# A change to a kernel

A Trainium2 kernel in Tile for eight cores. Each change is traced through the code before it is run; then its result is given, and at the end why.

## The inputs

From the reference program:

~~~python
kernel_name = 'mk_xattn_ffn_d1_seqx_r4_9a0e3e'
~~~

The reference program's inputs, by name, type and shape, before any split over the cores:

~~~text
x: bfloat16 [1, 2048, 256]
ctx_512: bfloat16 [1, 1601, 128]
L0_xattn_Wq: bfloat16 [256, 256]
L0_xattn_Wkv: bfloat16 [512, 128]
L0_xattn_Wo: bfloat16 [256, 256]
L0_ffn_kernel_router_DE: bfloat16 [256, 8]
L0_ffn_kernel_gating_EDF: bfloat16 [8, 256, 512]
L0_ffn_kernel_up_EDF: bfloat16 [8, 256, 512]
L0_ffn_kernel_down_EFD: bfloat16 [8, 512, 256]
~~~

## The kernel

This version passes the check below.

~~~python
import contextlib
import numpy as np
import concourse.bass as bass
from concourse import mybir
from concourse.masks import make_identity
from concourse.kernels.custom_comms.mesh import tile_mesh_allgather_device
F32 = mybir.dt.float32
BF = mybir.dt.bfloat16
ACT = mybir.ActivationFunctionType
ALU = mybir.AluOpType
T = 256
QB = 64
NB = T // QB
S = 1601
NJ = 12
E = 8
FF = 512
def input_shard_spec():
    return {"x": (None, ("core_a", "core_b", "hbm"), None)}
def _consts():
    c = np.zeros((128, 436), np.float32)
    p = np.arange(128)
    c[:, 0] = (p // 16) % 2 == 0
    c[:, 1] = (p // 16) % 2 == 1
    for h in range(8):
        c[:, 2 + h] = p // 16 == h
        c[:, 18 + 8 + h] = p // 16 == h
    for h in range(16):
        c[h, 34 + h % 2] = 1.0
        a = 164 + (h // 2) * 34 + (h % 2) * 17
        c[h, a:a + 17] = 1.0
    c[:, 36:164] = np.eye(128)
    return c
class _Buf:
    def __init__(self, pool):
        self.pool, self.users, self.left, self.t = pool, [], 0, None
class _Op:
    def __init__(self, eng, dur, fn, deps, p, acq, use, t):
        self.eng, self.dur, self.fn, self.p, self.acq, self.use, self.t = eng, dur, fn, p, acq, use, t
        self.deps = [d for d in deps if d is not None]
        self.outs, self.n, self.ready, self.end = [], len(self.deps), t, None
class _Sched:
    LAT = {("PE", "PE"): 0, ("DVE", "DVE"): 127, ("ACT", "ACT"): 30}
    def __init__(self, caps):
        self.caps, self.ops = dict(caps), []
    def op(self, eng, dur, fn, *deps, p=0.0, acq=None, use=(), t=0):
        o = _Op(eng, dur, fn, deps, p, acq, list(use), t)
        for d in o.deps:
            d.outs.append(o)
        for bf in o.use + ([acq] if acq else []):
            bf.users.append(o)
            bf.left += 1
        self.ops.append(o)
        return o
    def run(self):
        free = dict.fromkeys(("PE", "ACT", "DVE", "POOL"), 0)
        wait = {e: [o for o in self.ops if o.eng == e and o.n == 0] for e in free}
        now, running, order, todo = 0, [], [], len(self.ops)
        while todo or running:
            for e in free:
                if free[e] > now:
                    continue
                best = None
                for o in wait[e]:
                    if o.ready <= now and (o.acq is None or self.caps[o.acq.pool] > 0):
                        if best is None or o.p < best.p:
                            best = o
                if best is None:
                    continue
                wait[e].remove(best)
                if best.acq is not None:
                    self.caps[best.acq.pool] -= 1
                d = best.dur * (1.6 if e == "PE" and now < 7000 else 1)
                best.end = free[e] = now + d
                running.append(best)
                order.append(best)
                todo -= 1
            nxt = [o.end for o in running] + [o.ready for e in free for o in wait[e] if o.ready > now]
            assert nxt, "no operation can start"
            now = min(nxt)
            for o in [o for o in running if o.end <= now]:
                running.remove(o)
                for bf in o.use + ([o.acq] if o.acq else []):
                    bf.left -= 1
                    if bf.left == 0:
                        self.caps[bf.pool] += 1
                for c in o.outs:
                    c.n -= 1
                    c.ready = max(c.ready, o.end + self.LAT.get((o.eng, c.eng), 100))
                    if c.n == 0:
                        wait[c.eng].append(c)
        return order
def kernel(tc, ins, outs):
    nc = tc.nc
    x_d = ins["x"][0]
    z_d = ins["ctx_512"][0]
    wq_d, wkv_d, wo_d = ins["L0_xattn_Wq"], ins["L0_xattn_Wkv"], ins["L0_xattn_Wo"]
    wr_d = ins["L0_ffn_kernel_router_DE"]
    wg_d, wu_d, wd_d = (ins["L0_ffn_kernel_gating_EDF"], ins["L0_ffn_kernel_up_EDF"],
                        ins["L0_ffn_kernel_down_EFD"])
    out_d = outs[0][0]
    const_d = nc.inline_tensor(_consts(), name="kconsts")
    with contextlib.ExitStack() as st:
        cp = st.enter_context(tc.sbuf_pool(name="cp", bufs=1))
        wk = st.enter_context(tc.sbuf_pool(name="wk", bufs=2))
        ptp = st.enter_context(tc.sbuf_pool(name="ptp", bufs=12))
        ps_s = st.enter_context(tc.psum_pool(name="ps_s", bufs=2))
        ps_o = st.enter_context(tc.psum_pool(name="ps_o", bufs=1))
        ps_g = st.enter_context(tc.psum_pool(name="ps_g", bufs=2))
        ps_d = st.enter_context(tc.psum_pool(name="ps_d", bufs=1))
        ET = mybir.EngineType
        ordered = st.enter_context(contextlib.ExitStack())
        ordered.enter_context(tc.manual_schedule(engines={ET.PE, ET.Activation, ET.DVE}))
        sch = _Sched({"s": 2, "g": 2, "o": 1, "d": 1, "pt": 11})
        cur = [sch]
        def op(*a, **k):
            return cur[0].op(*a, **k)
        cst = cp.tile([128, 436], F32, name="cst")
        x_sb = cp.tile([128, 2, 256], BF, name="x_sb")
        z_sb = cp.tile([128, 13, 128], BF, name="z_sb")
        z64 = cp.tile([128, 128], BF, name="z64")
        wkv_sb = cp.tile([128, 4, 128], BF, name="wkv_sb")
        wq_sb = cp.tile([128, 2, 256], BF, name="wq_sb")
        wo_sb = cp.tile([128, 2, 256], BF, name="wo_sb")
        xr = x_d.rearrange("(t p) d -> p t d", p=128)
        wkvr = wkv_d.rearrange("(o p) l -> p o l", p=128)
        nc.sync.dma_start(out=x_sb[:, 0], in_=xr[:, 0])
        nc.scalar.dma_start(out=wkv_sb[:, 0], in_=wkvr[:, 0])
        nc.sync.dma_start(out=z_sb[:, 0:4, :], in_=z_d[0:512, :].rearrange("(p j) l -> p j l", p=128))
        nc.scalar.dma_start(out=wq_sb[:], in_=wq_d.rearrange("(o p) i -> p o i", p=128))
        nc.sync.dma_start(out=cst[:, 0:36], in_=const_d[:, 0:36])
        nc.sync.dma_start(out=z_sb[:, 4:12, :], in_=z_d[512:1536, :].rearrange("(p j) l -> p j l", p=128))
        nc.sync.dma_start(out=wkv_sb[:, 1:4], in_=wkvr[:, 1:4])
        nc.sync.dma_start(out=x_sb[:, 1], in_=xr[:, 1])
        nc.sync.dma_start(out=z64[0:64, :], in_=z_d[1536:1600, :])
        nc.sync.dma_start(out=z64[64:128, :], in_=z_d[1536:1600, :])
        nc.sync.dma_start(out=z_sb[0:1, 12, :], in_=z_d[1600:1601, :])
        nc.sync.dma_start(out=cst[:, 36:436], in_=const_d[:, 36:436])
        nc.sync.dma_start(out=wo_sb[:], in_=wo_d.rearrange("(o p) i -> p o i", p=128))
        x_res = cp.tile([64, NB, 256], BF, name="x_res")
        nc.sync.dma_start(out=x_res[:], in_=x_d.rearrange("(b p) d -> p b d", p=64))
        wr_b = cp.tile([128, 2, 8], BF, name="wr_b")
        nc.sync.dma_start(out=wr_b[:], in_=wr_d.rearrange("(k p) e -> p k e", p=128))
        wg = cp.tile([128, E, 2, FF], BF, name="wg")
        wu = cp.tile([128, E, 2, FF], BF, name="wu")
        wd = cp.tile([128, E, 4, 256], BF, name="wd")
        for e in range(E):
            nc.sync.dma_start(out=wg[:, e], in_=wg_d[e].rearrange("(k p) f -> p k f", p=128))
            nc.sync.dma_start(out=wu[:, e], in_=wu_d[e].rearrange("(k p) f -> p k f", p=128))
            nc.sync.dma_start(out=wd[:, e], in_=wd_d[e].rearrange("(f p) d -> p f d", p=128))
        vcopy = nc.vector.tensor_copy
        acopy = nc.scalar.copy
        def gbuf(shape, dt, name):
            return ps_g.tile(shape, dt, name=name, tag="g")
        def pe_evac(name, shape, dt, mm, evs, *deps, dur, p, t=0, pool="g", pe_p=None):
            bf = _Buf(pool)
            def go():
                bf.t = gbuf(shape, dt, name)
                mm(bf.t)
            m = op("PE", dur, go, *deps, p=p if pe_p is None else pe_p, acq=bf, t=t)
            return [op(e, d, (lambda f=f: f(bf.t)), m, p=pp, use=[bf]) for e, d, f, pp in evs]
        zz = cp.tile([128, 512], BF, name="zz")
        identb = cp.tile([128, 128], BF, name="identb")
        ident = cst[:, 36:164]
        nhalf = cp.tile([128, 2], F32, name="nhalf")
        onesb = cp.tile([128, 128], BF, name="onesb")
        tb = cp.tile([1, 1], F32, name="tb")
        V = cp.tile([128, NJ, 16, 17], BF, name="V")
        VL = cp.tile([128, 4, 2, 34], BF, name="VL")
        v1r = cp.tile([1, 16, 17], BF, name="v1r")
        Qp = [cp.tile([128, 2, T], BF, name=f"Qp{u}") for u in range(2)]
        Qz = [cp.tile([128, 4, 2, T], BF, name=f"Qz{u}") for u in range(2)]
        wr = cp.tile([128, 2, 8], F32, name="wr")
        o_zz = op("DVE", 280, lambda: nc.vector.memset(zz[:], 0.0), p=-9)
        op("ACT", 1400, lambda: nc.scalar.activation(tb[:], zz[0:1, 0:1], ACT.Exp), o_zz, p=-9, t=1400)
        o_id = op("POOL", 1700, lambda: make_identity(nc, identb[:]), p=-9)
        o_c = op("POOL", 170, lambda: (nc.gpsimd.memset(nhalf[:], -0.5), nc.gpsimd.memset(onesb[:], 1.0)), p=-8)
        o_qz0 = op("DVE", 1080, lambda: nc.vector.memset(Qz[0][:], 0.0), p=-8)
        def warm(n):
            dum = ps_d.tile([128, 512], F32, name="dum", tag="d")
            for _ in range(n):
                nc.tensor.matmul(dum[:], zz[:, 0:128], zz[:])
        op("PE", 1320, lambda: warm(5), o_zz, p=-9)
        xn = cp.tile([128, 2, 256], BF, name="xn")
        def ln1(t, arr, p):
            st1 = cp.tile([128, 6], F32, name=f"st1{t}")
            mv1 = cp.tile([128, 2], F32, name=f"mv1{t}")
            ve1 = cp.tile([128, 1], F32, name=f"ve1{t}")
            rs1 = cp.tile([128, 1], F32, name=f"rs1{t}")
            def f():
                nc.vector.bn_stats(st1[:], x_sb[:, t, :])
                nc.vector.bn_aggr(mv1[:], st1[:])
                nc.vector.tensor_scalar(ve1[:], mv1[:, 1:2], 1e-5, None, ALU.add)
            a = op("DVE", 740, f, p=p, t=arr)
            b = op("POOL", 505, lambda: nc.gpsimd.tensor_tensor(rs1[:], ve1[:], nhalf[:, 0:1], ALU.pow), a, o_c, p=-5)
            return op("DVE", 256, lambda: nc.vector.tensor_scalar(
                xn[:, t, :], x_sb[:, t, :], mv1[:, 0:1], rs1[:], ALU.subtract, ALU.mult), b, p=p)
        wkvT = cp.tile([128, 512], BF, name="wkvT")
        wqT = cp.tile([128, 2, 256], BF, name="wqT")
        zT = cp.tile([128, 13 * 128], BF, name="zT")
        zT1 = cp.tile([128, 1], BF, name="zT1")
        KT = [cp.tile([128, 13 * 128], BF, name=f"KT{u}") for u in range(2)]
        K1 = [cp.tile([128, 1], F32, name=f"K1{u}") for u in range(2)]
        xnT = cp.tile([128, 2, 256], BF, name="xnT")
        def tr4(src, n):
            def mm(ps):
                for i in range(n):
                    nc.tensor.transpose(ps[:, i * 128:(i + 1) * 128], src(i), identb[:])
            return mm
        def ztrans(c, eng, p, t):
            cp_ = acopy if eng == "ACT" else vcopy
            return pe_evac("pz", [128, 512], BF, tr4(lambda i: z_sb[:, 4 * c + i, :], 4),
                           [(eng, 478 if eng == "ACT" else 331, lambda ps: cp_(zT[:, c * 512:(c + 1) * 512], ps[:]), p)],
                           o_id, dur=264, p=p, t=t)[0]
        def kproj(u, c, eng, p, *deps):
            cp_ = acopy if eng == "ACT" else vcopy
            def mm(ps):
                nc.tensor.matmul(ps[:], wkvT[:, u * 128:(u + 1) * 128], zT[:, c * 512:(c + 1) * 512])
            return pe_evac("pk", [128, 512], F32, mm,
                           [(eng, 478 if eng == "ACT" else 598, lambda ps: cp_(KT[u][:, c * 512:(c + 1) * 512], ps[:]), p)],
                           *deps, dur=263, p=p)[0]
        def vproj(j0, p, *deps):
            def mm(ps):
                for i in range(2):
                    nc.tensor.matmul(ps[:, i, :], zT[:, (j0 + i) * 128:(j0 + i + 1) * 128], wkvT[:, 256:512])
            return pe_evac("pv", [128, 2, 256], F32, mm,
                           [("DVE", 598, lambda ps: vcopy(V[:, j0:j0 + 2, :, 0:16],
                                                          ps[:].rearrange("p i (h d) -> p i h d", d=16)), p)],
                           *deps, dur=263, p=p)[0]
        def xtrans(t, p, *deps):
            def mm(ps):
                for k in range(2):
                    nc.tensor.transpose(ps[:, k, :], xn[:, t, k * 128:(k + 1) * 128], identb[:])
            return pe_evac("px", [128, 2, 128], BF, mm,
                           [("DVE", 198, lambda ps: vcopy(xnT[:, :, t * 128:(t + 1) * 128], ps[:]), p)],
                           *deps, dur=132, p=p)[0]
        o_qz1 = op("POOL", 1735, lambda: nc.gpsimd.memset(Qz[1][:], 0.0), p=3)
        def qproj(u, t, p, *deps):
            ts = slice(t * 128, (t + 1) * 128)
            def mm(ps):
                for k in range(2):
                    nc.tensor.matmul(ps[:], wqT[:, k, u * 128:(u + 1) * 128], xnT[:, k, ts],
                                     start=(k == 0), stop=(k == 1))
            def ev(ps):
                for par in range(2):
                    nc.vector.tensor_scalar(Qp[u][:, par, ts], ps[:], cst[:, par:par + 1], None, ALU.mult)
            q = pe_evac("pqq", [128, 128], F32, mm, [("DVE", 516, ev, p)], *deps, dur=132, p=p)[0]
            def z():
                for g in range(4):
                    rs = slice(32 * g, 32 * g + 32)
                    nc.gpsimd.tensor_copy(Qz[u][rs, g, :, ts], Qp[u][rs, :, ts])
            return q, op("POOL", 1344, z, q, o_qz1 if u else o_qz0, p=t)
        J = -7.0
        o_xn0 = ln1(0, 2200, J)
        o_wk0 = pe_evac("pw", [128, 128], BF, tr4(lambda i: wkv_sb[:, 0, :], 1),
                        [("ACT", 158, lambda ps: acopy(wkvT[:, 0:128], ps[:]), J)], o_id, dur=66, p=J, t=2720)[0]
        o_z = [ztrans(0, "ACT", J, 3200)]
        o_xt0 = xtrans(0, J, o_xn0)
        def wq_mm(ps):
            for k in range(2):
                for o in range(2):
                    nc.tensor.transpose(ps[:, k, o * 128:(o + 1) * 128], wq_sb[:, o, k * 128:(k + 1) * 128], identb[:])
        o_wq = pe_evac("pq", [128, 2, 256], BF, wq_mm, [("DVE", 331, lambda ps: vcopy(wqT[:], ps[:]), J)],
                       o_id, dur=264, p=J, t=3650)[0]
        o_k = {(0, 0): kproj(0, 0, "ACT", J, o_wk0, o_z[0])}
        o_q = {(0, 0): qproj(0, 0, J, o_wq, o_xt0)}
        o_z.append(ztrans(1, "ACT", J + 1, 4700))
        jp = iter(range(1, 100))
        def nj():
            return 1 + next(jp) * 0.01
        o_k[0, 1] = kproj(0, 1, "DVE", J + 1, o_wk0, o_z[1])
        o_wkr = pe_evac("pwr", [128, 384], BF, tr4(lambda i: wkv_sb[:, i + 1, :], 3),
                        [("DVE", 265, lambda ps: vcopy(wkvT[:, 128:512], ps[:]), nj())], o_id, dur=198, p=nj(), t=5150)[0]
        o_z.append(ztrans(2, "DVE", nj(), 4700))
        o_k[0, 2] = kproj(0, 2, "DVE", nj(), o_wk0, o_z[2])
        o_q[1, 0] = qproj(1, 0, nj(), o_wq, o_xt0)
        o_k[1, 0] = kproj(1, 0, "DVE", nj(), o_wkr, o_z[0])
        o_v = {}
        o_v[0] = vproj(0, nj(), o_wkr, o_z[0])
        o_v[2] = vproj(2, nj(), o_wkr, o_z[0])
        o_k[1, 1] = kproj(1, 1, "DVE", nj(), o_wkr, o_z[1])
        o_v[4] = vproj(4, nj(), o_wkr, o_z[1])
        o_v[6] = vproj(6, nj(), o_wkr, o_z[1])
        o_k[1, 2] = kproj(1, 2, "DVE", nj(), o_wkr, o_z[2])
        o_v[8] = vproj(8, nj(), o_wkr, o_z[2])
        o_v[10] = vproj(10, nj(), o_wkr, o_z[2])
        o_vm = op("POOL", 848, lambda: nc.gpsimd.memset(V[:, :, :, 16:17], 1.0), p=1)
        def vlm():
            nc.gpsimd.memset(VL[:], 0.0)
            nc.gpsimd.memset(VL[0:64, :, 0, :].rearrange("p g (a c) -> p g a c", a=2)[:, :, :, 16:17], 1.0)
            nc.gpsimd.memset(VL[64:128, :, 1, :].rearrange("p g (a c) -> p g a c", a=2)[:, :, :, 16:17], 1.0)
            nc.gpsimd.memset(v1r[:], 1.0)
        o_vl = op("POOL", 600, vlm, p=2)
        o_wr = op("POOL", 136, lambda: nc.gpsimd.tensor_copy(wr[:], wr_b[:]), p=4, t=8200)
        woT = cp.tile([128, 2, 256], BF, name="woT")
        o_wo = []
        for o in range(2):
            wops = [cp.tile([128, 8, 16], BF, name=f"wop{o}{par}") for par in range(2)]
            def wcp(o=o, wops=wops):
                for par in range(2):
                    nc.gpsimd.tensor_copy(
                        wops[par][:], wo_sb[:, o, :].rearrange("p (r a d) -> p r a d", a=2, d=16)[:, :, par, :])
            c = op("POOL", 460, wcp, p=5, t=7700)
            def womm(ps, wops=wops):
                for par in range(2):
                    nc.tensor.transpose(ps[:, par, :], wops[par][:].rearrange("p r d -> p (r d)"), identb[:])
            o_wo.append(pe_evac("pw2", [128, 2, 128], BF, womm,
                                [("DVE", 198, lambda ps, o=o: vcopy(woT[:, :, o * 128:(o + 1) * 128], ps[:]), 3)],
                                c, o_id, dur=132, p=3)[0])
        V1 = cp.tile([16, 272], BF, name="V1")
        P1 = cp.tile([16, NB, 2, QB], BF, name="P1")
        kbs = [cp.tile([128, 16], BF, name=f"kb{u}") for u in range(2)]
        def lt_mm(ps):
            nc.tensor.transpose(ps[:, 0:128], z64[:], identb[:])
            nc.tensor.transpose(ps[:, 128:129], z_sb[0:1, 12, :], identb[0:1, 0:1])
        def lt_ev(ps):
            vcopy(zT[:, 1536:1664], ps[:, 0:128])
            vcopy(zT1[:], ps[:, 128:129])
        o_lt = pe_evac("pz3", [128, 256], BF, lt_mm, [("DVE", 200, lt_ev, nj())], o_id, dur=176, p=nj(), t=6300)[0]
        o_lk = []
        for u in range(2):
            def lk_mm(ps, u=u):
                nc.tensor.matmul(ps[:, 0:64], wkvT[:, u * 128:(u + 1) * 128], zT[:, 1536:1600])
                nc.tensor.matmul(ps[:, 64:65], wkvT[:, u * 128:(u + 1) * 128], zT1[:])
            def lk_ev(ps, u=u):
                vcopy(KT[u][:, 1536:1600], ps[:, 0:64])
                vcopy(K1[u][:], ps[:, 64:65])
                nc.vector.tensor_scalar(kbs[u][:], cst[:, 2 + 16 * u:18 + 16 * u], K1[u][:], None, ALU.mult)
            o_lk.append(pe_evac("pk3", [128, 65], F32, lk_mm, [("DVE", 470, lk_ev, nj())], o_lt, o_wkr, dur=70, p=nj())[0])
        def lv_mm(ps):
            nc.tensor.matmul(ps[:], zT[:, 1536:1664], wkvT[:, 256:512])
        def lv_ev(ps):
            for u in range(2):
                sl = slice(64 * u, 64 * u + 64)
                for a in range(2):
                    vcopy(VL[sl, :, u, 17 * a:17 * a + 16],
                          ps[sl, 128 * u:128 * u + 128].rearrange("p (g a d) -> p g a d", a=2, d=16)[:, :, a, :])
        o_lv = pe_evac("pv3", [128, 256], F32, lv_mm, [("DVE", 520, lv_ev, nj())], o_lt, o_wkr, o_vl, dur=131, p=nj())[0]
        o_v1r = pe_evac("pv1", [1, 256], F32, lambda ps: nc.tensor.matmul(ps[:], zT1[:], wkvT[:, 256:512]),
                        [("DVE", 390, lambda ps: vcopy(v1r[:, :, 0:16], ps[:].rearrange("p (h d) -> p h d", d=16)), nj())],
                        o_lt, o_wkr, o_vl, dur=180, p=nj())[0]
        o_v1 = pe_evac("pv1b", [16, 272], F32,
                       lambda ps: nc.tensor.matmul(ps[:], onesb[0:1, 0:16], v1r[:].rearrange("p h d -> p (h d)")),
                       [("DVE", 400, lambda ps: nc.vector.tensor_tensor(V1[:], ps[:], cst[0:16, 164:436], ALU.mult), 3)],
                       o_v1r, o_c, dur=200, p=3)[0]
        o_xt1 = xtrans(1, 3, ln1(1, 5600, 3))
        for u in range(2):
            o_q[u, 1] = qproj(u, 1, 3, o_wq, o_xt1)
        p1 = cp.tile([16, T], F32, name="p1")
        def k1_mm(ps):
            n = 0
            for u in range(2):
                for par in range(2):
                    nc.tensor.matmul(ps[:], kbs[u][:], Qp[u][:, par, :], start=(n == 0), stop=(n == 3))
                    n += 1
        o_p1e = pe_evac("ps1", [16, 256], F32, k1_mm,
                        [("ACT", 264, lambda ps: nc.scalar.activation(p1[:], ps[:], ACT.Exp, scale=0.25), 0)],
                        *o_lk, *[o_q[u, t][0] for u in range(2) for t in range(2)], dur=540, p=3)[0]
        def p1_ev():
            for par in range(2):
                nc.vector.tensor_scalar(P1[:, :, par, :], p1[:].rearrange("p (b q) -> p b q", b=NB),
                                        cst[0:16, 34 + par:35 + par], None, ALU.mult)
        o_p1 = op("DVE", 400, p1_ev, o_p1e, p=3)
        slots = [(b, s) for b in range(NB) for s in range(25)]
        banks = [(k, g) for k in range(25) for g in (0, 2, 1, 3)]
        tiles = [banks[i:i + 2] for i in range(0, 100, 2)]
        N_T = len(tiles)
        def scores(tl, mode, ps):
            for i in range(4):
                for bi, (k, g) in enumerate(tl):
                    b, s = slots[4 * k + i]
                    rows = {32: slice(32 * g, 32 * g + 32), 64: slice(64 * (g // 2), 64 * (g // 2) + 64),
                            128: slice(0, 128)}[mode]
                    r0 = rows.start
                    cols = slice(b * QB, (b + 1) * QB)
                    for u, keys, po in ([(s // 12, slice(s % 12 * 128, s % 12 * 128 + 128), 0)] if s < 24 else
                                        [(0, slice(1536, 1600), 0), (1, slice(1536, 1600), 64)]):
                        rhs = Qp[u][rows, :, cols] if mode == 32 else Qz[u][rows, g, :, cols]
                        nk = keys.stop - keys.start
                        nc.tensor.matmul(ps[po:po + nk, bi, i], KT[u][rows, keys], rhs, tile_position=(r0, po))
        o_exp, b_pt = [], []
        for ti, tl in enumerate(tiles):
            mode = 32 if ti < 4 else (128 if 13 <= ti < 22 else 64)
            bs, bp = _Buf("s"), _Buf("pt")
            deps, left = set(), 0
            for k, g in tl:
                for i in range(4):
                    b, s = slots[4 * k + i]
                    for u in ([s // 12] if s < 24 else [0, 1]):
                        q = o_q[u, b // 2]
                        deps |= {q[0] if mode == 32 else q[1], o_k[u, s % 12 // 4] if s < 24 else o_lk[u]}
                    left += s == 24
            def go(tl=tl, mode=mode, bs=bs):
                bs.t = ps_s.tile([128, 2, 4, 2, 64], F32, name="ps", tag="s")
                scores(tl, mode, bs.t)
            so = op("PE", (528 if mode == 128 else 373) + 55 * left, go, *deps, p=0 + ti * 0.001, acq=bs)
            def ex(bs=bs, bp=bp):
                bp.t = ptp.tile([128, 2, 4, 128], BF, name="ptile")
                nc.scalar.activation(bp.t[:].rearrange("p a b c -> p (a b c)"),
                                     bs.t[:].rearrange("p a b c d -> p (a b c d)"), ACT.Exp, scale=0.25)
            o_exp.append(op("ACT", 904, ex, so, p=2 + ti * 0.001, acq=bp, use=[bs]))
            b_pt.append(bp)
        o_bufs = [_Buf("o") for _ in range(NB)]
        o_av = {b: [] for b in range(NB)}
        for ti, tl in enumerate(tiles):
            per = {}
            for bi, (k, g) in enumerate(tl):
                for i in range(4):
                    b, s = slots[4 * k + i]
                    per.setdefault(b, []).append((s, g, bi, i))
            for b, items in per.items():
                deps = {o_exp[ti], o_vm}
                for s, g, bi, i in items:
                    deps.add(o_lv if s == 24 else o_v[s % 12 // 2 * 2])
                first = not o_av[b]
                def go(b=b, items=items, ti=ti, first=first):
                    if first:
                        o_bufs[b].t = ps_o.tile([128, 8, 34], F32, name="o_ps", tag="o")
                    o = o_bufs[b].t
                    for s, g, bi, i in items:
                        pslot = b_pt[ti].t[:, bi, i, :]
                        if s < 24:
                            u, j = divmod(s, 12)
                            pr = 4 * u + g
                            nc.tensor.matmul(o[:, pr, :], pslot,
                                             V[:, j, 2 * pr:2 * pr + 2, :].rearrange("p a c -> p (a c)"),
                                             start=first, stop=False, skip_group_check=True)
                            first = False
                        else:
                            nc.tensor.matmul(o[:].rearrange("p (u g) c -> p u g c", u=2)[:, :, g, :], pslot,
                                             VL[:, g, :, :], start=False, stop=False, skip_group_check=True)
                o_av[b].append(op("PE", 26 * len(items), go, *deps, *o_av[b][:1], p=20 + ti * 0.01,
                                  acq=o_bufs[b] if first else None,
                                  use=[b_pt[ti]] + ([] if first else [o_bufs[b]])))
        every = [cp.tile([64, 8, 258 if b == NB - 1 else 256], BF, name=f"every{b}") for b in range(NB)]
        rall = cp.tile([128, NB, 8], F32, name="rall")
        rcl = cp.tile([128, NB * 8], F32, name="rcl")
        rok = cp.tile([128, NB * 8], BF, name="rok")
        nok = cp.tile([64, 1], F32, name="nok")
        C = -3.0
        def chain(b, o_in=None):
            last = b == NB - 1
            t_ = {}
            def wt(name, shape, dt, bufs=2):
                if name not in t_:
                    t_[name] = wk.tile(shape, dt, name=name, bufs=bufs)
                return t_[name]
            def fin_o():
                nc.tensor.matmul(o_bufs[b].t[:].rearrange("p r c -> p (r c)"), P1[:, b].rearrange("p a q -> p (a q)"),
                                 V1[:], start=False, stop=True, skip_group_check=True)
            x = o_in or op("PE", 140, fin_o, *o_av[b], o_p1, o_v1, p=C, use=[o_bufs[b]])
            def norm():
                r, on, o = rall[:, b], wt("on", [128, 8, 16], F32), o_bufs[b].t
                for a in range(2):
                    sl = slice(64 * a, 64 * a + 64)
                    nc.vector.reciprocal(r[sl, :], o[sl, :, 17 * a + 16])
                for a in range(2):
                    sl = slice(64 * a, 64 * a + 64)
                    nc.vector.tensor_tensor(on[sl, :, :], o[sl, :, 17 * a:17 * a + 16],
                                            r[sl, :].unsqueeze(2).to_broadcast([64, 8, 16]), ALU.mult)
            x = op("DVE", 680, norm, x, p=C, use=[o_bufs[b]])
            fl = None
            if last and o_in is None:
                rf = rall[:].rearrange("p b r -> p (b r)")
                def safe():
                    nc.vector.tensor_scalar(rcl[:], rf, 1e-20, 1e20, ALU.max, ALU.min)
                    nc.vector.tensor_tensor(rok[:], rcl[:], rf, ALU.is_equal)
                fl = op("DVE", 330, safe, x, p=4)
                fl = pe_evac("pfl", [64, NB * 8], F32, lambda ps: nc.tensor.matmul(ps[:], onesb[:, 0:64], rok[:]),
                             [("DVE", 130, lambda ps: nc.vector.tensor_reduce(
                                 nok[:], ps[:], mybir.AxisListType.X, ALU.add), 1)], fl, dur=90, p=1)[0]
            def pt_mm(ps):
                nc.tensor.transpose(ps[:], t_["on"][:].rearrange("p r d -> p (r d)"), ident)
            def pt_ev(ps):
                oT = wt("oT", [128, 2, 128], BF)
                vcopy(oT[:, 0, :], ps[:])
                nc.vector.tensor_tensor(oT[:, 1, :], ps[:], oT[:, 0, :], ALU.subtract)
            x = pe_evac("pt", [128, 128], F32, pt_mm, [("DVE", 527, pt_ev, C)], x, dur=131, p=C)[0]
            def wo_mm(ps):
                n = 0
                for hl in range(2):
                    for a in range(2):
                        nc.tensor.matmul(ps[:], t_["oT"][:, hl, 64 * a:64 * a + 64], woT[:, a, :],
                                         start=(n == 0), stop=(n == 3))
                        n += 1
            def wo_ev(ps):
                x1 = wt("x1", [64, 256], F32, 4)
                st2, mv2, ve2 = wt("st2", [64, 6], F32), wt("mv2", [64, 2], F32), wt("ve2", [64, 1], F32)
                nc.vector.tensor_tensor(x1[:], ps[:], x_res[:, b, :], ALU.add)
                nc.vector.bn_stats(st2[:], x1[:])
                nc.vector.bn_aggr(mv2[:], st2[:])
                nc.vector.tensor_scalar(ve2[:], mv2[:, 1:2], 1e-5, None, ALU.add)
            x = pe_evac("pw3", [64, 256], F32, wo_mm, [("DVE", 1200, wo_ev, C)], x, *o_wo, dur=530, p=C)[0]
            x = op("POOL", 505, lambda: nc.gpsimd.tensor_tensor(
                wt("rs2", [64, 1], F32)[:], t_["ve2"][:], nhalf[0:64, 0:1], ALU.pow), x, o_c, p=C)
            x = op("DVE", 323, lambda: nc.vector.tensor_scalar(
                wt("xn2", [64, 256], F32)[:], t_["x1"][:], t_["mv2"][:, 0:1], t_["rs2"][:], ALU.subtract, ALU.mult), x, p=C)
            def px_mm(ps):
                for k in range(2):
                    nc.tensor.transpose(ps[:, k, :], t_["xn2"][:, k * 128:(k + 1) * 128], cst[0:64, 36:100])
            x, xb = pe_evac("px2", [128, 2, 64], F32, px_mm,
                            [("DVE", 198, lambda ps: vcopy(wt("xT", [128, 2, 64], F32)[:], ps[:]), C - 0.1),
                             ("DVE", 198, lambda ps: vcopy(wt("xTb", [128, 2, 64], BF, 4)[:], ps[:]), C)],
                            x, dur=132, p=C)
            def pr_mm(ps):
                for k in range(2):
                    nc.tensor.matmul(ps[:], t_["xT"][:, k, :], wr[:, k, :], start=(k == 0), stop=(k == 1))
            def r1(ps):
                nc.vector.max(wt("m8", [64, 8], F32)[:], ps[:])
                nc.vector.tensor_scalar(wt("nm", [64, 1], F32)[:], t_["m8"][:, 0:1], -0.5, None, ALU.mult)
                vcopy(wt("lg", [64, 8], F32)[:], ps[:])
            x = pe_evac("pr", [64, 8], F32, pr_mm, [("DVE", 345, r1, C)], x, o_wr, dur=250, p=C)[0]
            x = op("ACT", 130, lambda: nc.scalar.activation(
                wt("te", [64, 8], F32)[:], t_["lg"][:], ACT.Tanh, scale=0.5, bias=t_["nm"][:]), x, p=-1)
            def r2():
                td, pe, sm, p8 = (wt("td", [64, 8], F32), wt("pe", [64, 8], F32), wt("sm", [64, 1], F32),
                                  wt("p8", [64, 8], F32))
                nc.vector.tensor_scalar(td[:], t_["te"][:], -1.0, 1.0, ALU.mult, ALU.add)
                nc.vector.reciprocal(td[:], td[:])
                nc.vector.scalar_tensor_tensor(pe[:], t_["te"][:], 1.0, td[:], ALU.add, ALU.mult, accum_out=sm[:])
                nc.vector.max(p8[:], pe[:])
                nc.vector.reciprocal(sm[:], sm[:])
                nc.vector.scalar_tensor_tensor(wt("dp", [64, 1], F32)[:], p8[:, 0:1], p8[:, 1:2], sm[:],
                                               ALU.subtract, ALU.mult)
            x = op("DVE", 1180, r2, x, p=C)
            x = op("ACT", 94, lambda: nc.scalar.activation(
                wt("t2", [64, 2], F32)[:, 0:1], t_["dp"][:], ACT.Tanh, scale=0.5), x, p=-1)
            def r3():
                f = 1.0 if last else 0.5
                t2, wa, wb, w = t_["t2"], wt("wa", [64, 8], F32), wt("wb", [64, 8], F32), wt("w", [64, 8], BF)
                nc.vector.tensor_scalar(t2[:, 1:2], t2[:, 0:1], -0.5 * f, 0.5 * f, ALU.mult, ALU.add)
                nc.vector.tensor_scalar(wa[:], t_["lg"][:], t_["m8"][:, 0:1], t2[:, 0:1], ALU.is_ge, ALU.mult)
                nc.vector.tensor_scalar(wb[:], t_["lg"][:], t_["m8"][:, 1:2], t2[:, 1:2], ALU.is_ge, ALU.mult)
                nc.vector.scalar_tensor_tensor(w[:], wa[:], f, wb[:], ALU.mult, ALU.add)
            x = op("DVE", 850, r3, x, p=C)
            x = op("DVE" if last else "POOL", 602 if last else 995, lambda: (nc.vector if last else nc.gpsimd).tensor_tensor(
                wt("wdg", [64, 8, 64], BF)[:], identb[0:64, 0:64].unsqueeze(1).to_broadcast([64, 8, 64]),
                t_["w"][:].unsqueeze(2).to_broadcast([64, 8, 64]), ALU.mult), x, p=C)
            def xw_ev(k):
                def f(ps):
                    nc.vector.tensor_tensor(wt("xw", [128, 2, 8, 64], BF, 4)[:, k], ps[:],
                                            t_["xTb"][:, k, :].unsqueeze(1).to_broadcast([128, 8, 64]), ALU.mult)
                return f
            xws = pe_evac("pwb", [128, 8, 64], F32, lambda ps: nc.tensor.matmul(
                ps[:].rearrange("p e t -> p (e t)"), onesb[0:64, :], t_["wdg"][:].rearrange("p e t -> p (e t)")),
                [("DVE", 602, xw_ev(0), C), ("DVE", 602, xw_ev(1), C)], x, xb, dur=263, p=C)
            bd = _Buf("d")
            F = 30 + 5 * b
            prev, sh, o_down = [], {}, []
            for e in range(E):
                if last and e % 8 in (0, 1, 2, 3, 6, 7):
                    new = e % 2 == 0
                    bg = sh.setdefault(e // 2, _Buf("s"))
                else:
                    new, bg = True, _Buf("g")
                h = {}
                def pg(bg=bg, e=e):
                    return bg.t[:, e % 2].rearrange("p (a f) c q -> p a (f c) q", a=2) if bg.pool == "s" else bg.t
                def gate(e=e, bg=bg, new=new, pg=pg):
                    if new:
                        bg.t = (ps_s.tile([128, 2, 4, 2, 64], F32, name="pg3", tag="s") if bg.pool == "s" else
                                gbuf([128, 2, 4, 64], F32, "pg"))
                    for f in range(4):
                        for k in range(2):
                            nc.tensor.matmul(pg()[:, 0, f, :], wg[:, e, k, f * 128:(f + 1) * 128], t_["xTb"][:, k, :],
                                             start=(k == 0), stop=(k == 1))
                def up(e=e, pg=pg):
                    for f in range(4):
                        for k in range(2):
                            nc.tensor.matmul(pg()[:, 1, f, :], wu[:, e, k, f * 128:(f + 1) * 128],
                                             t_["xw"][:, k, e, :], start=(k == 0), stop=(k == 1))
                def act(h=h, pg=pg):
                    h["th"] = wk.tile([128, 4, 64], F32, name="th", bufs=6)
                    if last:
                        nc.scalar.activation(h["th"][:], pg()[:, 0], ACT.Silu)
                    else:
                        nc.scalar.activation(h["th"][:], pg()[:, 0], ACT.Tanh, scale=0.5)
                def prod(h=h, pg=pg):
                    a = h["th"]
                    if not last:
                        a = wk.tile([128, 4, 64], F32, name="a")
                        nc.vector.scalar_tensor_tensor(a[:], h["th"][:], 1.0, pg()[:, 0], ALU.add, ALU.mult)
                    h["h"] = wk.tile([128, 4, 64], BF, name="h", bufs=8)
                    nc.vector.tensor_tensor(h["h"][:], a[:], pg()[:, 1], ALU.mult)
                def down(e=e, h=h):
                    if e == 0:
                        bd.t = ps_d.tile([128, 2, 64], F32, name="pd", tag="d")
                    for dd in range(2):
                        for f in range(4):
                            nc.tensor.matmul(bd.t[:, dd, :], wd[:, e, f, dd * 128:(dd + 1) * 128], h["h"][:, f, :],
                                             start=(e == 0 and f == 0 and dd == 0), stop=(e == E - 1 and f == 3),
                                             skip_group_check=True)
                gdeps = [xb] + ([] if last else xws) + ([o_exp[-1]] if last else []) + ([] if new else [prev[-1]])
                og = op("PE", 264, gate, *gdeps, p=F + 2 + e * 0.01, acq=bg if new else None, use=[] if new else [bg])
                prev.append(og)
                ou = op("PE", 264, up, og, *xws, p=F + 1 + e * 0.01, use=[bg])
                oa = op("ACT", 264, act, og, ou if not last else None, p=1 if not last else 3, use=[bg])
                oh = op("DVE", 335 if last else 800, prod, oa, ou, p=5, use=[bg])
                o_down.append(op("PE", 264, down, oh, *o_down[:1], p=F + e * 0.01,
                                 acq=bd if e == 0 else None, use=[] if e == 0 else [bd]))
            x = op("DVE", 198, lambda: vcopy(wt("ds", [128, 2, 64], F32)[:], bd.t[:]), *o_down, p=C + 0.5, use=[bd])
            def pf_mm(ps):
                for dd in range(2):
                    nc.tensor.transpose(ps[:, dd * 128:(dd + 1) * 128], t_["ds"][:, dd, :], ident)
            def pf_ev(ps):
                n = 258 if last else 256
                Y = wt(f"Y{n}", [64, n], BF)
                if last:
                    nc.vector.tensor_scalar(Y[:, 256:258], nok[:].to_broadcast([64, 2]), -1.0, 128.0 * NB * 8,
                                            ALU.mult, ALU.add)
                nc.vector.tensor_tensor(Y[:, 0:256], ps[:], t_["x1"][:], ALU.add)
                tile_mesh_allgather_device(tc, every[b][:], Y[:], "R p f -> S p R f", replica_groups=[list(range(8))])
                nc.sync.dma_start(out=out_d.rearrange("(r b p) d -> b p r d", r=8, p=64)[b], in_=every[b][:, :, 0:256])
            pe_evac("pf", [64, 256], F32, pf_mm, [("DVE", 335, pf_ev, C + 0.5)], x, fl, dur=264, p=C + 0.5)
        for b in range(NB):
            chain(b)
        for o in sch.run():
            o.fn()
        ordered.close()
        bad = cp.tile([1, 1], F32, name="bad")
        badi = cp.tile([1, 1], mybir.dt.int32, name="badi")
        nc.vector.tensor_reduce(bad[:], every[NB - 1][0:1, :, 256], mybir.AxisListType.X, ALU.max)
        nc.vector.tensor_scalar(badi[:], bad[:], 1.0, None, ALU.min)
        flag = nc.values_load(badi[0:1, 0:1], min_val=0, max_val=1)
        VS = cp.tile([65, 16, 17], BF, name="VS")
        with tc.If(flag > 0):
            for u in range(2):
                vcopy(KT[u][:, 1600:1601], K1[u][:])
            vcopy(zT[:, 1600:1601], zT1[:])
            pv = gbuf([65, 256], F32, "pvs")
            nc.tensor.matmul(pv[:], zT[:, 1536:1601], wkvT[:, 256:512])
            vcopy(VS[:, :, 0:16], pv[:].rearrange("p (h d) -> p h d", d=16))
            nc.vector.memset(VS[:, :, 16:17], 1.0)
            for b in range(NB):
                cols = slice(b * QB, (b + 1) * QB)
                o = ps_o.tile([128, 8, 34], F32, name="o_ps", tag="o")
                for pr in range(8):
                    u, g = divmod(pr, 4)
                    qs = wk.tile([128, 128], BF, name="qs")
                    vcopy(qs[:].rearrange("p (a q) -> p a q", a=2), Qz[u][:, g, :, cols])
                    m2 = wk.tile([128, 2], F32, name="m2")
                    for c in range(2):
                        n = 1024 if c == 0 else 577
                        ps = ps_s.tile([128, 1024], F32, name="pm", tag="s")
                        for k0 in range(0, n, 512):
                            k1 = min(k0 + 512, n)
                            nc.tensor.matmul(ps[:, k0:k1], qs[:], KT[u][:, c * 1024 + k0:c * 1024 + k1])
                        nc.vector.reduce_max(m2[:, c:c + 1], ps[:, 0:n], mybir.AxisListType.X)
                    m = wk.tile([128, 1], F32, name="m")
                    mh = wk.tile([128, 1], BF, name="mh")
                    ml = wk.tile([128, 1], F32, name="ml")
                    mhf = wk.tile([128, 1], F32, name="mhf")
                    nc.vector.tensor_tensor(m[:], m2[:, 0:1], m2[:, 1:2], ALU.max)
                    vcopy(mh[:], m[:])
                    vcopy(mhf[:], mh[:])
                    nc.vector.tensor_tensor(ml[:], m[:], mhf[:], ALU.subtract)
                    dg = wk.tile([128, 2, 128], BF, name="dg")
                    nc.vector.tensor_scalar(dg[:, 0], ident, mhf[:], -1.0, ALU.mult, ALU.mult)
                    nc.vector.tensor_scalar(dg[:, 1], ident, ml[:], -1.0, ALU.mult, ALU.mult)
                    for js in (range(0, 8), range(8, 13)):
                        ps = ps_s.tile([128, 8, 128], F32, name="pse", tag="s")
                        pt = ptp.tile([128, 8, 128], BF, name="ptile")
                        for i, j in enumerate(js):
                            nk = 128 if j < NJ else 65
                            nc.tensor.matmul(ps[0:nk, i], KT[u][:, j * 128:j * 128 + nk], qs[:], start=True, stop=False)
                            for d in range(2):
                                nc.tensor.matmul(ps[0:nk, i], onesb[:, 0:nk], dg[:, d], start=False, stop=(d == 1))
                        nf = sum(j < NJ for j in js)
                        nc.scalar.activation(pt[:, 0:nf], ps[:, 0:nf], ACT.Exp, scale=0.25)
                        if nf < len(js):
                            nc.scalar.activation(pt[0:65, nf], ps[0:65, nf], ACT.Exp, scale=0.25)
                        for i, j in enumerate(js):
                            vs = V[:, j, 2 * pr:2 * pr + 2, :] if j < NJ else VS[:, 2 * pr:2 * pr + 2, :]
                            nc.tensor.matmul(o[:, pr, :], pt[0:128 if j < NJ else 65, i],
                                             vs.rearrange("p a c -> p (a c)"), start=(pr == 0 and j == 0),
                                             stop=(pr == 7 and j == NJ), skip_group_check=True)
                o_bufs[b].t = o
                cur[0] = _Sched({})
                chain(b, op("DVE", 0, lambda: None))
                for q in cur[0].ops:
                    q.fn()
~~~

## The check

Each version is built for the chip and then run in the instruction-level simulator with its race detector on. The run must end, and the outputs must be finite and agree with the reference within bounds. A version can fail by a data race, a semaphore race, a deadlock, NaN or inf, wrong values, a read of memory that it has not written, or a refusal by the build. The simulator fills memory that was never written with NaN and refuses most reads of bytes that still belong to an earlier tile. Tile gives a tile its slot at its first write; tiles of one tag take their slots in the order in which the code first writes them, while other ready work may be reordered; a deadlock over slots is found when the kernel is built.

## Change 1, to the kernel above

~~~diff
--- before.py
+++ after.py
@@ -53,7 +53,7 @@
         self.ops.append(o)
         return o
     def run(self):
-        free = dict.fromkeys(("PE", "ACT", "DVE", "POOL"), 0)
+        free = dict.fromkeys(("PE", "ACT", "DVE", "POOL", "GATHER"), 0)
         wait = {e: [o for o in self.ops if o.eng == e and o.n == 0] for e in free}
         now, running, order, todo = 0, [], [], len(self.ops)
         while todo or running:
@@ -432,7 +432,11 @@
                 o_av[b].append(op("PE", 26 * len(items), go, *deps, *o_av[b][:1], p=20 + ti * 0.01,
                                   acq=o_bufs[b] if first else None,
                                   use=[b_pt[ti]] + ([] if first else [o_bufs[b]])))
-        every = [cp.tile([64, 8, 258 if b == NB - 1 else 256], BF, name=f"every{b}") for b in range(NB)]
+        every = [cp.tile([64, 8, 256], BF, name=f"every{b}") for b in range(NB)]
+        unsafe = cp.tile([64, 2], BF, name="unsafe")
+        unsafes = cp.tile([64, 8, 2], BF, name="unsafes")
+        bad = cp.tile([1, 1], F32, name="bad")
+        badi = cp.tile([1, 1], mybir.dt.int32, name="badi")
         rall = cp.tile([128, NB, 8], F32, name="rall")
         rcl = cp.tile([128, NB * 8], F32, name="rcl")
         rok = cp.tile([128, NB * 8], BF, name="rok")
@@ -459,16 +463,25 @@
                     nc.vector.tensor_tensor(on[sl, :, :], o[sl, :, 17 * a:17 * a + 16],
                                             r[sl, :].unsqueeze(2).to_broadcast([64, 8, 16]), ALU.mult)
             x = op("DVE", 680, norm, x, p=C, use=[o_bufs[b]])
-            fl = None
             if last and o_in is None:
                 rf = rall[:].rearrange("p b r -> p (b r)")
                 def safe():
                     nc.vector.tensor_scalar(rcl[:], rf, 1e-20, 1e20, ALU.max, ALU.min)
                     nc.vector.tensor_tensor(rok[:], rcl[:], rf, ALU.is_equal)
+                def share(ps):
+                    nc.vector.tensor_reduce(nok[:], ps[:], mybir.AxisListType.X, ALU.add)
+                    nc.vector.tensor_scalar(unsafe[:], nok[:].to_broadcast([64, 2]), -1.0, 128.0 * NB * 8,
+                                            ALU.mult, ALU.add)
+                    tile_mesh_allgather_device(tc, unsafes[:], unsafe[:], "R p f -> S p R f",
+                                               replica_groups=[list(range(8))])
                 fl = op("DVE", 330, safe, x, p=4)
                 fl = pe_evac("pfl", [64, NB * 8], F32, lambda ps: nc.tensor.matmul(ps[:], onesb[:, 0:64], rok[:]),
-                             [("DVE", 130, lambda ps: nc.vector.tensor_reduce(
-                                 nok[:], ps[:], mybir.AxisListType.X, ALU.add), 1)], fl, dur=90, p=1)[0]
+                             [("DVE", 330, share, 1)], fl, dur=90, p=1)[0]
+                ga = op("GATHER", 6000, lambda: None, fl)
+                def count():
+                    nc.vector.tensor_reduce(bad[:], unsafes[0:1, :, 0], mybir.AxisListType.X, ALU.max)
+                    nc.vector.tensor_scalar(badi[:], bad[:], 1.0, None, ALU.min)
+                op("DVE", 350, count, ga, p=8)
             def pt_mm(ps):
                 nc.tensor.transpose(ps[:], t_["on"][:].rearrange("p r d -> p (r d)"), ident)
             def pt_ev(ps):
@@ -570,7 +583,7 @@
                             nc.tensor.matmul(pg()[:, 1, f, :], wu[:, e, k, f * 128:(f + 1) * 128],
                                              t_["xw"][:, k, e, :], start=(k == 0), stop=(k == 1))
                 def act(h=h, pg=pg):
-                    h["th"] = wk.tile([128, 4, 64], F32, name="th", bufs=6)
+                    h["th"] = wk.tile([128, 4, 64], F32, name="th", bufs=10)
                     if last:
                         nc.scalar.activation(h["th"][:], pg()[:, 0], ACT.Silu)
                     else:
@@ -580,7 +593,7 @@
                     if not last:
                         a = wk.tile([128, 4, 64], F32, name="a")
                         nc.vector.scalar_tensor_tensor(a[:], h["th"][:], 1.0, pg()[:, 0], ALU.add, ALU.mult)
-                    h["h"] = wk.tile([128, 4, 64], BF, name="h", bufs=8)
+                    h["h"] = wk.tile([128, 4, 64], BF, name="h", bufs=20)
                     nc.vector.tensor_tensor(h["h"][:], a[:], pg()[:, 1], ALU.mult)
                 def down(e=e, h=h):
                     if e == 0:
@@ -603,24 +616,16 @@
                 for dd in range(2):
                     nc.tensor.transpose(ps[:, dd * 128:(dd + 1) * 128], t_["ds"][:, dd, :], ident)
             def pf_ev(ps):
-                n = 258 if last else 256
-                Y = wt(f"Y{n}", [64, n], BF)
-                if last:
-                    nc.vector.tensor_scalar(Y[:, 256:258], nok[:].to_broadcast([64, 2]), -1.0, 128.0 * NB * 8,
-                                            ALU.mult, ALU.add)
-                nc.vector.tensor_tensor(Y[:, 0:256], ps[:], t_["x1"][:], ALU.add)
+                Y = wt("Y", [64, 256], BF)
+                nc.vector.tensor_tensor(Y[:], ps[:], t_["x1"][:], ALU.add)
                 tile_mesh_allgather_device(tc, every[b][:], Y[:], "R p f -> S p R f", replica_groups=[list(range(8))])
-                nc.sync.dma_start(out=out_d.rearrange("(r b p) d -> b p r d", r=8, p=64)[b], in_=every[b][:, :, 0:256])
-            pe_evac("pf", [64, 256], F32, pf_mm, [("DVE", 335, pf_ev, C + 0.5)], x, fl, dur=264, p=C + 0.5)
+                nc.sync.dma_start(out=out_d.rearrange("(r b p) d -> b p r d", r=8, p=64)[b], in_=every[b][:])
+            pe_evac("pf", [64, 256], F32, pf_mm, [("DVE", 335, pf_ev, C + 0.5)], x, dur=264, p=C + 0.5)
         for b in range(NB):
             chain(b)
         for o in sch.run():
             o.fn()
         ordered.close()
-        bad = cp.tile([1, 1], F32, name="bad")
-        badi = cp.tile([1, 1], mybir.dt.int32, name="badi")
-        nc.vector.tensor_reduce(bad[:], every[NB - 1][0:1, :, 256], mybir.AxisListType.X, ALU.max)
-        nc.vector.tensor_scalar(badi[:], bad[:], 1.0, None, ALU.min)
         flag = nc.values_load(badi[0:1, 0:1], min_val=0, max_val=1)
         VS = cp.tile([65, 16, 17], BF, name="VS")
         with tc.If(flag > 0):
~~~

### Trace

1. The hunks, in order.
 - `run`: a fifth queue name, "GATHER", in the Python list scheduler only.
 - Tiles: `every[3]` shrinks from 258 to 256 columns; `unsafe` [64,2] BF and `unsafes` [64,8,2] BF are new; `bad`, `badi` are allocated earlier.
 - `chain`: `fl = None` goes. `share` now reduces into `nok`, writes `unsafe` and gathers it into `unsafes`; a dummy op `ga` and a DVE op `count` follow.
 - `th` goes from 6 to 10 bufs and `h` from 8 to 20.
 - `pf_ev`: one tag `Y` of 256 columns; the flag columns and the `fl` dependency go.
 - Tail: the two DVE instructions making `badi` leave the place after `ordered.close()`.

2. Does the new queue name break the scheduler? `wait` is built by `for e in free`, so it has a "GATHER" key before `wait[c.eng].append(c)` uses it. `ga` has one dependency, enters when `fl` ends plus the default latency 100, and runs for 6000 with `lambda: None`. `acq` is None, so no cap is touched. `count` becomes ready 100 later on DVE. While `ga` runs, its `o.end` is in `nxt`, so the assertion does not fire. In `order`, `share` stands before `ga` and `ga` before `count`. The fallback path never calls `run`, and there `o_in` is set, so no GATHER op is made. Closed.

3. Name check. `fl` is now assigned and used only inside `if last and o_in is None`; the call of `pe_evac("pf", ...)` passes only `x`. Nothing else reads it. `every[b][:, :, 0:256]` became `every[b][:]`, the same shape [64,8,256] as the DRAM view `[b]`, whose order is p r d. The old read `every[NB - 1][0:1, :, 256]` would be out of bounds now, but it is removed.

4. Who writes the bytes that `count` reads? On each core `rok` holds 1 or 0 in [128,32]; the ones matmul gives [64,32] column sums; the reduction gives `nok` up to 128*32 = 4096. `unsafe` is `-nok + 128.0 * NB * 8`, so 0 where all are good and positive otherwise. The bf16 rounding keeps 0 exact and any positive integer count positive. Both columns and all 64 rows are written. The gather uses "R p f -> S p R f" with f = 2, filling [64,8,2]. `unsafes[0:1, :, 0]` is eight elements with step 2, maximised into `bad`, clamped to 1 into int32 `badi`. The arithmetic is that of the removed lines. `values_load` reads `badi` after `ordered.close()`, and `count` has been traced by then. No byte is read unwritten, provided the gather fills its whole destination, as its map says.

5. Is the new read ordered with the remote writes? The body of `tile_mesh_allgather_device` is not printed. The call takes `tc` and the destination tile, as the `every` gathers do, and `count` reads that same tile `unsafes` later in program order. Tile tracks reads after writes by tile access. The dummy 6000 is only an estimate of time; were it short, the DVE would wait longer at `count`. It is not relied on for safety.

6. Can that wait become a cycle? `count` stalls the DVE until all eight cores have sent. Each core sends from `share`, which depends on `norm` of block 3, `safe` and the `pfl` matmul. `ga` depends on `share`, so in every core's fixed DVE order `share` precedes `count`. The schedule is the same for all cores, since it depends only on Python constants. A stalled core has therefore already issued what its peers need. Could the gather's sending instruction sit on Pool or SP behind work needing DVE instructions after `count`? Those would be traced later than `count`; Tile may move other ready work forward, but an instruction depending on a later DVE result is not ready before `count`. The order of the five gathers is also the same on each core. No cycle shows in the printed lines.

7. Small rows: f = 2 is 4 bytes per partition and rank. The Trainium skill's DMA page warns that transfers below 512 B lose line rate through a read-modify-write. Eight senders write neighbouring 4-byte pieces of one 32-byte row. Do they name the same bytes? The R index separates them: rank r writes elements 2r and 2r+1. The ranges are disjoint, so the race detector has no overlap to report. Whether the helper accepts so small a row is in lines left out; that remains a residual risk.

8. Operand legality of the additions. `share` reads PSUM once, in `tensor_reduce`, with an F32 SBUF output; the second instruction reads only `nok`, by broadcast along the free dimension, and writes bf16 in SBUF. `count` is SBUF to SBUF on one partition. Same-engine order: `nok` to `unsafe` and `bad` to `badi` are read-after-write pairs on DVE. The Trainium skill's Vector page warns that such pairs are not safe by issue order; here the waits are Tile's from its tracked accesses, and no critical section is in use.

9. `th` slots. `og` acquires `bg`, and `oh` uses it, so a `th` is live only while its buffer is held. Cap "g" is 2 with one expert each; cap "s" is 2 with two experts each in the last block: 2 + 4 = 6. Ten slots exceed this bound in any schedule.

10. `h` slots. These are not in the caps: prod writes `h` on DVE, down reads it on PE. Eight slots served the old order; the order now differs by a 330 instead of 130 op and `count`. Can a prod wait on a down placed behind something needing that prod? The down of expert e waits on `oh` of e and on the first down, plus `bd`. With 8 per block, 20 slots cover two whole blocks and half a third. A cycle would need a down at least 20 prods behind, placed after PE work that depends on the blocked prod or on a later DVE result. Downs have the smallest p within their block (F against F+1, F+2), and an older block has a smaller F. The "d" buffer is freed by the `ds` copy at p = C + 0.5 = -2.5, ahead of prods at 5. A backlog of three blocks is not suggested.

11. `Y` slots: four blocks now rotate through two. Block 2 takes block 0's slot and block 3 takes block 1's, each after the earlier gather has read it. Those gathers need only peers' earlier work. The fallback repeats this with all cores in one branch, because `badi` is the maximum over the same eight gathered values.

12. SBUF space: `th` grows 4*1024 = 4096 B and `h` 12*512 = 6144 B per partition. The `cp` tiles total about 116,700 B, of which the weights are 49,152 and `every` 16,384. `ptp` is 12*2048 = 24,576. `wk` is about 48,000, with `th` 10,240, `h` 10,240 and `xw` 8192. The sum is near 189,300 B, against about 208 KiB (212,992 B) usable by the Trainium skill's SBUF page. About 23 KiB is left. PSUM tiles are unchanged.

13. Removing `fl` from `pf` takes away a wait that only served `nok` in `Y`; `Y` no longer reads `nok`, so no reader loses its order. `rall` is rewritten in the fallback only after `safe` in program order.

14. Weighing: no certain fault was found. The riskiest new access is `count` reading `unsafes` in the fixed DVE order; it closes on `ga = op("GATHER", 6000, lambda: None, fl)` placing it after `share`, with Tile tracking the tile itself. What remains is the unseen helper with 4-byte rows, and a slot cycle over `h`. The forecast is a pass.

Verdict before the run: it passes the check (chance of passing: 84 in 100).

### Result

The version passed the check.

## Why change 1 passed

A near version deadlocked:

~~~text
concourse.bass_interp.DeadlockException: Deadlock detected!
Tile h_2607 (needed by I-2608, InstTensorTensor from kernel.py::597) is waiting for a slot of tag 'h' (without tag= or offset=, a tile's tag is its name) of pool 'wk' (bufs=8); all of that tag's slots are held by h_2350, h_2381, h_2453, h_2484, h_2517, h_2540, h_2563, h_2586.
If the tiles on a line above must be live at the same time, raise bufs= for their tag or give some of them another tag.
Core 0, ins I-2619, InstMatmult from kernel.py::603 deadlocked waiting for instruction I-2608, InstTensorTensor from kernel.py::597 to complete in instruction I-2619
[cut]
~~~

From that version to this one:

~~~diff
--- before.py
+++ after.py
@@ -584,5 +584,5 @@
                                              t_["xw"][:, k, e, :], start=(k == 0), stop=(k == 1))
                 def act(h=h, pg=pg):
-                    h["th"] = wk.tile([128, 4, 64], F32, name="th", bufs=6)
+                    h["th"] = wk.tile([128, 4, 64], F32, name="th", bufs=10)
                     if last:
                         nc.scalar.activation(h["th"][:], pg()[:, 0], ACT.Silu)
@@ -594,5 +594,5 @@
                         a = wk.tile([128, 4, 64], F32, name="a")
                         nc.vector.scalar_tensor_tensor(a[:], h["th"][:], 1.0, pg()[:, 0], ALU.add, ALU.mult)
-                    h["h"] = wk.tile([128, 4, 64], BF, name="h", bufs=8)
+                    h["h"] = wk.tile([128, 4, 64], BF, name="h", bufs=20)
                     nc.vector.tensor_tensor(h["h"][:], a[:], pg()[:, 1], ALU.mult)
                 def down(e=e, h=h):
~~~

The place that could most easily break is the rotation of `h` in pool `wk`. The list scheduler's caps cover only "s", "g", "o", "d" and "pt"; no cap counts `h` slots, and `th` is bounded only through the PSUM buffer that its product holds. Each `h` is written by `prod` on DVE and released only after its `down` matmuls on PE, and both engines follow the fixed order that `run` returned. If that order puts more prods ahead of the downs than there are slots, the DVE write waits for a `down`, and PE cannot reach that `down` when work placed ahead of it needs the blocked write or a later DVE result.

The near version shows it. With `bufs=8`, tile h_2607 needed by I-2608 found all eight slots held, and the matmul I-2619 at the `down` code waited for I-2608. The printed part is cut; likely PE reaches the releasing downs only behind I-2619.

The line that prevents it is `name="h", bufs=20`. `NB` is 4 and `E` is 8, so the main pass writes 32 `h` tiles; 20 is not a bound by construction, but the pass shows that it is enough for this order. In the passing kernel before the change, eight slots sufficed. The near version differs from this one only in the two `bufs` values, so the other hunks must have changed the order; the new `share` length and `count` are the likely reasons. The `th` increase is not shown to be needed by the message.

On a chip. No chip run of this version is shown, and a pass in the simulator leaves that open.

The trace in hindsight. The forecast was right. Step 10 decided it: it named the `h` cycle through downs, but closed on a guess, "A backlog of three blocks is not suggested". It gave no count of prods ahead of downs, and the near run shows the backlog did exceed eight.

Step 9 holds: each product reads its `th` while the PSUM buffer is held, and the recount 2 + 2·2 = 6 gives its bound.

One sentence of step 10 is too wide: "Downs have the smallest p within their block" holds only against the gate and up matmuls, since the block's other PE operations, such as `fin_o` at `C`, have a smaller p. Steps 5, 6 and 7 rested on the unseen gather helper; the pass settles those doubts for the simulator only.

To carry over. When a change reorders work under a fixed per-engine schedule, count for every rotating tag that the scheduler does not model how many writes precede the reads that release its slots, and compare that with `bufs`.
